# A change to a kernel

A Trainium2 kernel in raw Bass. Each change is traced through the code before it is run; then its result is given, and at the end why.

## The inputs

The reference program's inputs, by name, type and shape:

~~~text
x: float32 [8, 128, 512]
ctx_4096: float32 [8, 128, 512]
g_xattn: float32 [2]
g_ffn: float32 [2]
L0_xattn_Wq: float32 [512, 4096]
L0_xattn_Wk: float32 [512, 1024]
L0_xattn_Wv: float32 [512, 1024]
L0_xattn_Wo: float32 [4096, 512]
L0_xattn_q_norm_w: float32 [128]
L0_xattn_k_norm_w: float32 [128]
L0_ffn_w_gate: float32 [1376, 512]
L0_ffn_w_up: float32 [1376, 512]
L0_ffn_w_down: float32 [512, 1376]
L1_ffn_router_w: float32 [512, 16]
L1_ffn_router_b: float32 [16]
L1_ffn_router_bias: float32 [16]
L1_ffn_ew1: float32 [16, 512, 128]
L1_ffn_eb1: float32 [16, 128]
L1_ffn_ew2: float32 [16, 512, 128]
L1_ffn_eb2: float32 [16, 128]
L1_ffn_ew3: float32 [16, 128, 512]
L1_ffn_eb3: float32 [16, 512]
L1_ffn_sw1: float32 [512, 256]
L1_ffn_sb1: float32 [256]
L1_ffn_sw2: float32 [512, 256]
L1_ffn_sb2: float32 [256]
L1_ffn_sw3: float32 [256, 512]
L1_ffn_sb3: float32 [512]
~~~

## The kernel

This version passes the check below. Parts that the changes do not touch are left out, as marked.

~~~python
from contextlib import ExitStack
import concourse.bass as bass
from concourse import mybir
F32 = mybir.dt.float32
F32R = mybir.dt.float32r
ALU = mybir.AluOpType
ACT = mybir.ActivationFunctionType
AX = mybir.AxisListType
BF16 = mybir.dt.bfloat16
I32 = mybir.dt.int32
I8 = mybir.dt.int8
U32 = mybir.dt.uint32
P = 128
D = 512
KC = D // P
NB = 8
G = 8
R = 4
PAIRS = NB // 2
# ... lines 20 to 27 left out
E = 16
EG = 4
TOP = 2
SHARED = 2
BLOCKS = NB * TOP
TILES = BLOCKS + E - 1
TL = 32
# ... lines 35 to 37 left out
CTX_SCALE = float(P) ** -0.5
# ... lines 39 to 44 stand in the diff
        def sb(name, shape, dt=F32):
            return top.enter_context(nc.sbuf_tensor(name, shape, dt))
        def sem(name):
            return top.enter_context(nc.semaphore(name))
        x_sb = sb("x_sb", [P, NB, D])
        ident = sb("ident", [P, P])
# ... lines 51 to 55 left out
        ln_mv = [sb(f"ln_mv{i}", [P, NB, 2]) for i in range(2)]
# ... lines 57 to 59 left out
        router_wr = sb("router_wr", [P, KC, E])
        router_wh = sb("router_wh", [P, KC, E], F32R)
# ... lines 62 to 67 left out
        pos_row = sb("pos_row", [P, P])
# ... lines 69 to 76 left out
        sel = sb("sel", [P, P])
        sel_t = sb("sel_t", [P, TL + 2], F32R)
# ... lines 79 to 81 left out
        place_id = sb("place_id", [P, TOP * NB])
        start = nc.sbuf_base
        at = [start]
        def put(name, shape, dt=F32):
            size = 4
            for n in shape[1:]:
                size *= n
            t = nc.alloc_sbuf_tensor_at(name, shape, dt, offset=at[0])
            at[0] += -(-size // 32) * 32
            return t
# ... lines 92 to 117 left out
        here = at[0]
        ctx_raw = put("ctx_raw", [P, KC, NB * P])
        at[0] = here
# ... lines 121 to 124 left out
        at[0] = start
# ... lines 126 to 139 left out
        tr_end, at[0] = at[0], tr_at
        twice = put("twice", [P, 2, 2 * D], I32)
        whole = put("whole", [P, 2, 2 * D], I8)
        at[0] = tr_end
        stage_at = at[0]
        at[0] = stage_at - NB * P * 4
        gate_t = put("gate_t", [P, NB * P], F32R)
        at[0] = gu_at
        s_raw = put("s_raw", [P, SHARED, EW])
        at[0] = gu_at - 2 * EW * 4
        weights_at = at[0]
        y_back = put("y_back", [P, NB, TOP * D])
        at[0] = stage_at
# ... lines 153 to 168 stand in the diff
        at[0] += 2 * D * 4 + 2 * D * 4
        bias_t = put("bias_t", [P, EW // 2], F32R)
        inner_at = at[0]
# ... lines 172 to 177 stand in the diff
        at[0] = weights_at
        weights = put("weights", [P, max(moved) + EW])
        at[0] = inner_at
        iq = put("iq", [P, CH, NB * P], F32R)
        silu_gate = put("silu_gate", [P, 2, D])
        at[0] = inner_at
        at[0] = gu_at + SHARED * EW * 4
        e12_hi = put("e12_hi", [P, 2, 2 * KC, P], F32R)
        e12_lo = put("e12_lo", [P, 2, 2 * KC, P], F32R)
        at[0] = inner_at + 2 * SHARED * 2 * D * 4
# ... lines 188 to 190 left out
        e_h = put("e_h", [P, 2, D])
        h_hi = put("h_hi", [P, SHARED, 2, D], F32R)
        h_lo = put("h_lo", [P, SHARED, 2, D], F32R)
        logits_t = put("logits_t", [E, 2, 4 * P])
        here = at[0]
        at[0] = inner_at
        block_w = put("block_w", [P, 2, 2 * D])
        at[0] = inner_at + 2 * SHARED * 2 * D * 4
        y_rows = put("y_rows", [P, 2, D])
        at[0] = e_h_at + 2 * D * 4
        diagonal = put("diagonal", [P, len(PE_TILES) * TOP, P])
        at[0] = here
        r_score, r_masked, r_work, r_rest, r_both, slot = (
            put(n, [P, NB, E]) for n in ("r_score", "r_masked", "r_work", "r_rest", "r_both", "slot"))
        here = at[0]
# ... lines 206 to 223 stand in the diff
        g_silu = put("g_silu", [P, 2, P])
        g_ht = put("g_ht", [P, 2, P])
        bank = [top.enter_context(nc.psum_tensor(f"bank{i}", [P, 512], F32)) for i in range(8)]
        ln_rows = [first_rows, moe_rows]
# ... lines 228 to 235 left out
        x_loaded = [sem(f"x_loaded{i}") for i in range(PAIRS)]
# ... lines 237 to 240 left out
        ctx_loaded = [sem(f"ctx_loaded{i}") for i in range(PAIRS)]
# ... lines 242 to 247 left out
        ln_transposed = [sem(f"ln_transposed{i}") for i in range(2)]
        ln_hi_ready = [sem(f"ln_hi_ready{i}") for i in range(2)]
        ln_lo_ready = [sem(f"ln_lo_ready{i}") for i in range(2)]
# ... lines 251 to 272 left out
        s_loaded = sem("s_loaded")
# ... lines 274 to 282 stand in the diff
        x_rows_turned, x_cols_ready = sem("x_rows_turned"), sem("x_cols_ready")
        g_done, g_silu_ready, g_ht_ready = sem("g_done"), sem("g_silu_ready"), sem("g_ht_ready")
        block_w_ready = sem("block_w_ready")
# ... lines 286 to 292 stand in the diff
        wd_hi_ready = sem("wd_hi_ready")
# ... lines 294 to 306 left out
        context_done = sem("context_done")
# ... lines 308 to 315 stand in the diff
        e_lo_ready = sem("e_lo_ready")
# ... lines 317 to 319 left out
        h_hi_ready = sem("h_hi_ready")
        h_lo_ready = sem("h_lo_ready")
# ... lines 322 to 334 stand in the diff
            return eng.matmul(out_ap, a_hi, b_hi, start=False, stop=stop)
        def ln_bank(s, i):
            if s == 0 and NB // 2 <= i < NB:
                return bank[i - 2]
            return bank[6 + i % 2] if s == 0 and NB <= i < 2 * NB else bank[2 * s + i % 2]
        shared_order = ((0, 0), (1, 0), (0, 1), (1, 1))
# ... lines 341 to 366 left out
        def _(sp):
# ... lines 368 to 373 left out
            def load_group(g):
                first = isinstance(g, int)
# ... lines 376 to 436 left out
            def load_weights(first, last):
                for e in range(first, last):
                    at_w = moved[e] if e < 2 else e * EW
                    sp.dma_start(weights[:, at_w:at_w + EW], r_w[e, :, :]).then_inc(weights_loaded, 16)
# ... lines 441 to 449 left out
            load_weights(0, 1)
            load_weights(7, 14)
            sp.wait_ge(x2_ready, 2 * NB)
# ... lines 453 to 469 stand in the diff
            sp.wait_ge(stored, 16 * NB)
        @block.gpsimd
        def _(pool):
            pool.memset(ident[:, :], 0.0).then_inc(consts_ready, 1)
# ... lines 474 to 479 left out
            def routing_maps():
# ... lines 481 to 490 left out
                pool.memset(first_step[:, E:E + 1], float(TL)).then_inc(maps_ready, 1)
# ... lines 492 to 494 left out
                pool.memset(sel[:, :], 0.0).then_inc(maps_ready, 1)
# ... lines 496 to 571 left out
            def gu_low(c, j, width):
                pool.wait_ge(gu_hi_ready, c + 1)
                pool.tensor_tensor(gu_lo[:, j, :, :, 0:width].rearrange("p a c n -> p (a c) n"),
                                   gu_raw[:, j, :, :, 0:width].rearrange("p a c n -> p (a c) n"),
                                   gu_hi[:, j, :, :, 0:width].bitcast(F32).rearrange("p a c n -> p (a c) n"),
                                   ALU.subtract).then_inc(gu_lo_ready, 1)
            def wd_low(c, j, width):
                pool.wait_ge(wd_hi_ready, c + 1)
                dst = bass.ds(c, 1)
                pool.tensor_tensor(wd_lo[0:width, dst, :].rearrange("p a n -> p (a n)"), wd_raw[0:width, j, :],
                                   wd_hi[0:width, dst, :].rearrange("p a n -> p (a n)").bitcast(F32),
                                   ALU.subtract).then_inc(wd_lo_ready, 1)
# ... lines 584 to 591 left out
            for t in range(3, NB):
# ... lines 593 to 601 stand in the diff
                                   e12_hi[:, e, :, :].bitcast(F32).rearrange("p c n -> p (c n)"),
                                   ALU.subtract).then_inc(e_lo_ready, 1)
            def outer_low(e):
                pool.wait_ge(e_hi_ready, SHARED + e + 1)
                pool.tensor_tensor(e3_lo[:, e, :], s_raw[:, e, 2 * D:EW], e3_hi[:, e, :].bitcast(F32),
                                   ALU.subtract).then_inc(e_lo_ready, 1)
# ... lines 608 to 615 left out
            def hidden_low(n):
                pool.wait_ge(h_hi_ready, n + 1)
                e, half = shared_order[n]
                pool.tensor_tensor(h_lo[:, e, half, :], e_h[:, n % 2, :], h_hi[:, e, half, :].bitcast(F32),
                                   ALU.subtract).then_inc(h_lo_ready, 1)
# ... lines 621 to 623 left out
            pool.wait_ge(ln_transposed[0], 3 * NB)
            pool.memset(first_rows[:, :, :], 0.0).then_inc(gate_step, 1)
# ... lines 626 to 632 stand in the diff
            pool.wait_ge(gate_step, 4)
# ... lines 634 to 645 stand in the diff
                pool.wait_ge(y_rows_ready, j + 1)
                pool.indirect_dma_start(y_dram[:, :], bass.IndirectOffsetOnAxis(ap=place_i[:, j:j + 1], axis=0),
                                        y_rows[:, j % 2, :], None, bounds_check=TOP * NB * P - 1, oob_is_err=False)\
                    .then_inc(y_stored[j % 2], 16)
            for j in range(4):
                gather(j)
            pool.wait_ge(tokens_ready, 2)
# ... lines 653 to 658 left out
        def _(act):
            def ln_high(i, dst, s=0):
                act.wait_ge(ln_transposed[s], i + 1)
                act.activation(dst, ln_bank(s, i)[:, :].rearrange("p (c n) -> p c n", c=KC), ACT.Copy)\
                   .then_inc(ln_hi_ready[s], 1)
            def wkv_high(g):
                act.wait_ge(wkv_loaded, g * 16 + 16)
                act.wait_ge(kv_done, g * (2 * PAIRS))
                act.activation(wkv_hi[:, :, :], wkv_raw[:, :, :], ACT.Copy).then_inc(wkv_hi_ready, 1)
            def wq_high(g):
                act.wait_ge(wq_loaded, g * 16 + 16)
                act.wait_ge(q_done, g * (2 * PAIRS))
                for h in range(R):
                    cols = slice(h * HD, h * HD + HD)
                    act.activation(wq_hi[:, :, cols], wq_raw[:, :, cols], ACT.Copy).then_inc(wq_hi_ready, 1)
            def wo_high(g):
                act.wait_ge(wo_loaded, g * 16 + 16)
                act.wait_ge(y_done, g * NB)
                for h in range(R):
                    act.activation(wo_hi[:, h, :], wo_raw[:, h, :], ACT.Copy).then_inc(wo_hi_ready, 1)
# ... lines 679 to 826 left out
            def outer_high(e):
                act.activation(e3_hi[:, e, :], s_raw[:, e, 2 * D:EW], ACT.Copy).then_inc(e_hi_ready, 1)
            def silu_of(n):
                e, half = shared_order[n]
                act.wait_ge(h_done, 2 * n + 1)
                if n >= 2:
                    act.wait_ge(h_lo_ready, n - 1)
                act.activation(e_h[:, n % 2, :], inner_bank(n, 0)[:, :], ACT.Silu, bias=b12[:, e, 0:1]).then_inc(silu_ready, 1)
            def hidden_high(n):
                e, half = shared_order[n]
                act.wait_ge(h_ready, n + 1)
                act.activation(h_hi[:, e, half, :], e_h[:, n % 2, :], ACT.Copy).then_inc(h_hi_ready, 1)
            def shared_rows(t):
                act.wait_ge(e_done, t + 1)
# ... lines 841 to 847 stand in the diff
# ... lines 848 to 859 left out
            def copy_logits(half):
                act.wait_ge(router_done, half + 1)
                act.activation(logits_t[:, half, :], route_bank[half][0:E, :], ACT.Copy).then_inc(logits_copied, 1)
            for s in range(NB + 3):
# ... lines 864 to 869 left out
# ... lines 870 to 876 stand in the diff
                        act.wait_ge(context_done, s - 1)
                    act.activation(sim[:, :], bank[6][:, 0:P], ACT.Exp, bias=sim_bias[:, :], scale=CTX_SCALE,
                                   accum_out=sim_sum[:, :]).then_inc(sim_exp, 1)
# ... lines 880 to 895 left out
            act.activation(gate_rows_of[:, :, 0:2, 0:E].bitcast(F32R),
                           gate_rows_of[:, :, 2, 0:E].unsqueeze(2).broadcast_to([P, NB, 2, E]), ACT.Copy)\
               .then_inc(gate_step, 1)
            hidden_high(2)
# ... lines 900 to 907 stand in the diff
# ... lines 908 to 910 left out
# ... lines 911 to 917 stand in the diff
# ... lines 918 to 924 left out
            def take_y(j):
                act.wait_ge(r_done, j + 1)
                if j >= 2:
                    act.wait_ge(y_stored[j % 2], 16 * (j // 2))
                act.activation(y_rows[:, j % 2, :], bank[6 + j % 2][:, :], ACT.Copy).then_inc(y_rows_ready, 1)
# ... lines 930 to 932 left out
            for j in range(TILES):
                if j + 1 < TILES:
                    routed_silu(j + 1)
# ... lines 936 to 941 stand in the diff
                act.wait_ge(sum_copied, n + 1)
                act.dma_start(out[t, :, :], x_sb[:, t, :]).then_inc(stored, 16)
        @block.vector
        def _(dve):
            def ln_stats_of(i, t, s=0):
                dve.bn_stats(ln_stats[s][:, i % NB, :], x_sb[:, t, :]).then_inc(ln_stat[s], 1)
                dve.wait_ge(ln_stat[s], 3 * i + 1)
                dve.bn_aggr(ln_mv[s][:, i % NB, :], ln_stats[s][:, i % NB, :]).then_inc(ln_stat[s], 1)
                dve.wait_ge(ln_stat[s], 3 * i + 2)
                dve.tensor_scalar(ln_var[s][:, i % NB, :], ln_mv[s][:, i % NB, 1:2], LN_EPS, None, ALU.add)\
# ... lines 952 to 962 stand in the diff
                dve.tensor_tensor(lo, ln_bank(s, i)[:, :].rearrange("p (c n) -> p c n", c=KC), hi.bitcast(F32),
                                  ALU.subtract).then_inc(ln_lo_ready[s], 1)
# ... lines 965 to 970 left out
            def k_norm(pair):
# ... lines 972 to 974 left out
                for i in range(4):
                    dve.tensor_tensor_reduce(k_junk[:, i, :], k_rows[:, i, :], k_rows[:, i, :], 1.0 / HD, 0.0, ALU.mult,
                                             ALU.add, k_ss[:, i:i + 1]).then_inc(k_ss_ready, 1)
                dve.wait_ge(k_ss_ready, pair * 4 + 4)
                dve.tensor_scalar(k_var[:, :], k_ss[:, :], RMS_EPS, None, ALU.add).then_inc(k_var_ready, 1)
# ... lines 980 to 1202 left out
            def step(ins):
                steps[0] += 1
                ins.then_inc(router_step, 1)
                dve.wait_ge(router_step, steps[0])
# ... lines 1207 to 1282 left out
            def router_choice():
                step(dve.tensor_scalar(r_low[:, :, :], r_above[:, :, :], EG_KEPT - 0.5, LOW, ALU.is_gt, ALU.mult))
                step(dve.tensor_tensor(by_group(r_masked), by_group(r_score), spread(r_low[:, :, :], E // EG), ALU.add))
                first_of_largest(r_masked[:, :, :], E, r_work[:, :, :], r_pick[:, 0, :, :], pick_order[:, 0:NB])
                step(dve.scalar_tensor_tensor(out=r_rest[:, :, :], in0=r_pick[:, 0, :, :], scalar=LOW,
# ... lines 1288 to 1299 stand in the diff
                                              in1=pos_row[:, 0:E], op0=ALU.min, op1=ALU.add))
                step(dve.tensor_scalar(sel_from[:, :], first_step[:, 0:E], token_id[:, 0:1], None, ALU.is_le))
                for col in (0, 32):
                    dve.scalar_tensor_tensor(out=sel[:, col:col + E], in0=first_step[:, 1:E + 1], scalar=token_id[:, 0:1],
                                             in1=sel_from[:, :], op0=ALU.is_gt, op1=ALU.mult).then_inc(sel_step, 1)
            def places():
                step(dve.tensor_tensor(slot[:, :, :], start_slot[:, :].unsqueeze(1).broadcast_to([P, NB, E]),
                                       bank[6][:, 0:NB * E].rearrange("p (t e) -> p t e", e=E), ALU.add))
                step(dve.tensor_tensor(r_mult[:, :, :, :], r_pick[:, :, :, :],
                                       slot[:, :, :].unsqueeze(1).broadcast_to([P, TOP, NB, E]), ALU.mult))
                step(dve.tensor_reduce(dest[:, :].rearrange("p (c t) -> p c t", c=TOP), r_mult[:, :, :, :], AX.X, ALU.add))
                step(dve.tensor_scalar(dest_block[:, :], dest[:, :], 0.5 - P / 2, 1.0 / P, ALU.add, ALU.mult))
# ... lines 1312 to 1348 stand in the diff
                step(dve.tensor_tensor(r_mult[:, :, :, :], r_pick[:, :, :, :],
                                       gates[:, :, :].unsqueeze(1).broadcast_to([P, TOP, NB, E]), ALU.mult))
                step(dve.tensor_reduce(slot_gates[:, :].rearrange("p (c t) -> p c t", c=TOP), r_mult[:, :, :, :], AX.X,
                                       ALU.add))
            def hidden(n):
                e, half = shared_order[n]
                dve.wait_ge(silu_ready, n + 1)
# ... lines 1356 to 1365 stand in the diff
            def routed_hidden(j):
# ... lines 1367 to 1369 left out
                dve.scalar_tensor_tensor(out=g_ht[:, j % 2, :], in0=bank[j % 2][:, P:2 * P], scalar=block_b[:, 1, j:j + 1],
                                         in1=g_silu[:, j % 2, :], op0=ALU.add, op1=ALU.mult).then_inc(g_ht_ready, 1)
            def take_weights(j):
# ... lines 1373 to 1378 left out
                at_w = dve.value_load(offset_i[0:1, j:j + 1], min_val=0, max_val=max(moved))
# ... lines 1380 to 1386 stand in the diff
                dve.wait_ge(e_done, NB)
                for t in PE_TILES:
                    for c in range(TOP):
                        col = c * NB + t
                        dve.tensor_scalar(diagonal[:, PE_TILES.index(t) * TOP + c, :], ident[:, :],
# ... lines 1392 to 1399 stand in the diff
            take_logits(0)
# ... lines 1401 to 1403 left out
            router_groups()
# ... lines 1405 to 1419 stand in the diff
                routed_hidden(j)
                if j + 2 < TILES:
# ... lines 1422 to 1431 left out
        def _(pe):
            pe.wait_ge(consts_ready, 6)
# ... lines 1434 to 1440 stand in the diff
                half = i // 2
# ... lines 1442 to 1465 left out
            def kv_half(g, p, half):
                pair = g * PAIRS + p
                first = isinstance(pair, int) and pair == 0 and half == 0
                if half == 0:
                    if p == 0:
                        pe.wait_ge(wkv_lo_ready, 1 if first else 2 * g + 2)
# ... lines 1472 to 1664 left out
            def context(t):
# ... lines 1666 to 1669 left out
                pe.matmul(bank[7][:, :], sim[:, :], ctx_rows[:, t % 2, :], start=True, stop=True)\
# ... lines 1671 to 1677 stand in the diff
                    pe.wait_ge(silu_ready, 1)
# ... lines 1679 to 1689 left out
            def inner_part(n, i, chunks=range(KC)):
                e, half = shared_order[n]
                if i == 0 and 0 in chunks:
                    pe.wait_ge(e_lo_ready, e + 1)
                    if n >= 2:
                        pe.wait_ge(h_ready, n - 1)
                tok = slice(half * D, half * D + D)
                for k in chunks:
                    mm = three(pe, inner_bank(n, i)[:, :], e12_hi[:, e, i * KC + k, :], e12_lo[:, e, i * KC + k, :],
                               xt_hi[:, k, tok], xt_lo[:, k, tok], k == 0, k == KC - 1)
                if KC - 1 in chunks:
                    mm.then_inc(h_done, 1)
            def outer(t):
                half, tok = t // 4, slice(t % 4 * P, t % 4 * P + P)
                if t % 4 == 0:
                    pe.wait_ge(e_lo_ready, 2 * SHARED)
                    pe.wait_ge(h_lo_ready, 2 * half + 2)
# ... lines 1707 to 1713 stand in the diff
                if t < 2:
                    pe.wait_ge(gate_step, 8)
                pe.matmul(bank[4 + t % 2][:, :], gate_t[:, t * P:t * P + P], bias_t[:, 2 * P:EW // 2],
                          start=False, stop=True).then_inc(e_done, 1)
            def turn_gates():
# ... lines 1719 to 1721 left out
                for t in range(NB):
# ... lines 1723 to 1729 stand in the diff
                for back in range(1, NB + 1):
# ... lines 1731 to 1749 stand in the diff
                pe.matmul(bank[6][0:1, 0:TL], expert_at[0:E, :], sel_t[0:E, 0:TL].bitcast(F32), start=True,
                          stop=True)
                pe.matmul(bank[6][0:1, TL:2 * TL], block_at[0:E, 0:1], sel_t[0:E, 0:TL].bitcast(F32), start=True,
# ... lines 1753 to 1758 stand in the diff
                    pe.wait_ge(x_cols_ready, j - 1)
# ... lines 1760 to 1766 stand in the diff
# ... lines 1767 to 1791 left out
            for s in range(NB + 2):
# ... lines 1793 to 1810 left out
                if s == NB - 1:
                    pe.wait_ge(down_cut, 4 * (NB - 1) + 2)
                    inner_part(0, 0, range(0, 2))
                if s == NB:
# ... lines 1815 to 1838 stand in the diff
            pe.wait_ge(logits_ready, 2)
# ... lines 1840 to 1853 stand in the diff
            def load_offset(j):
                at_weights.append(pe.value_load(offset_i[0:1, j:j + 1], min_val=0, max_val=max(moved)))
                at_cols.append(pe.value_load(offset_i[0:1, TL + j:TL + j + 1], min_val=0, max_val=min(j, BLOCKS - 1) * D))
# ... lines 1857 to 1862 left out
            for j in range(TILES):
# ... lines 1864 to 1868 left out
                if j + 4 < TILES:
# ... lines 1870 to 1879 stand in the diff
                mm.then_inc(summed, 1)
def kernel(**inputs):
# ... lines 1882 to 1924 left out
    rows_dram = nc.dram_tensor("rows_dram", (NB * P, D), F32, kind="Internal").ap()
    y_dram = nc.dram_tensor("y_dram", (TOP * NB * P, D), F32, kind="Internal").ap()
    build(nc, rows_dram=rows_dram, y_dram=y_dram, out=out, **args)
    r = run_bass_kernel_spmd(nc, [arrays], core_ids=[0])
    return r.results[0]["out"]
~~~

## The check

Each version is built for the chip and then run in the instruction-level simulator with its race detector on. The run must end, and the outputs must be finite and agree with the reference within bounds. A version can fail by a data race, a semaphore race, a deadlock, NaN or inf, wrong values, a read of memory that it has not written, or a refusal by the build. The simulator fills memory that was never written with NaN and refuses most reads of bytes that still belong to an earlier tile. The race detector takes semaphore waits and drains, with what follows from them, as order. Queue order serves between TensorE's matmuls and transposes, except in the row-tile case below; on another engine it does not order a compute instruction's write after an earlier compute instruction's read, whatever the distance. It also counts as data races, when nothing orders them, two engines on one PSUM bank and 32-partition quadrant, reads included; two matmuls from different row tiles of one tiling mode into one bank and quadrant; and two Pool instructions in which different Q7 cores both read or both write the same 16 partitions, the cores being counted from each operand's start partition. A wait on an engine's compute instruction covers its earlier compute instructions. Most reads of SBUF or PSUM bytes last written under another tensor's name are refused, padding included.

## Change 1, to the kernel above

~~~diff
--- before.py
+++ after.py
@@ -39,6 +39,7 @@
 LOW = -3.0e38
 EG_KEPT = 2
 PE_TILES = (2, 5)
+LOADS = ((0, 1), (1, 1), (2, 2), (4, 2), (6, 1), (7, 1))
 def build(nc, x, ctx, ctx_t, g_xattn, g_ffn, wq, wkv, wo, q_w, k_w, w_gate, w_up, w_down, router_w, router_b,
           router_bias, s_w, s_b12, r_w, e_b, rows_dram, y_dram, out):
     with ExitStack() as top:
@@ -153,16 +154,12 @@
         ctx_rows = put("ctx_rows", [P, 2, D])
         ctx_cols = put("ctx_cols", [P, 2, KC, P])
         q3 = put("q3", [P, KC, P])
-        sim = put("sim", [P, P])
         rows_at = at[0]
         bias_raw = put("bias_raw", [P, EW // 2])
         at[0] = rows_at
-        moe_rows = put("moe_rows", [P, 2, D])
-        sim_max, sim_bias = put("sim_max", [P, 1]), put("sim_bias", [P, 1])
-        sim_sum, sim_inv = put("sim_sum", [P, 1]), put("sim_inv", [P, 1])
+        moe_rows = put("moe_rows", [P, 3, D])
         at[0] = stage_at
         at_pos = put("at_pos", [P, TOP * NB, P], F32R)
-        at_token = put("at_token", [P, TOP * NB, BLOCKS + TL], F32R)
         at[0] = stage_at
         x_rows = put("x_rows", [P, 4, D])
         expert_1_at = at[0]
@@ -172,6 +169,8 @@
         expert_0_at = inner_at + SHARED * 2 * D * 4
         at[0] = start
         x_cols = put("x_cols", [P, BLOCKS * D])
+        at[0] = start + 12 * D * 4
+        first_x_rows = put("first_x_rows", [P, 4, D])
         at[0] = start + 8 * D * 4
         s_rows = put("s_rows", [P, 4, D])
         moved = [(expert_0_at - weights_at) // 4, (expert_1_at - weights_at) // 4]
@@ -206,18 +205,24 @@
         at[0] = here - 5 * NB * E * 4
         at_block = put("at_block", [P, TOP * NB, BLOCKS])
         at[0] = here
+        sim = put("sim", [P, P])
+        at[0] = here
         r_pick = put("r_pick", [P, TOP, NB, E])
         r_mult = put("r_mult", [P, TOP, NB, E])
         r_gmax, r_above, r_low = (put(n, [P, NB, EG]) for n in ("r_gmax", "r_above", "r_low"))
         r_over, r_same = (put(n, [P, NB, EG, EG]) for n in ("r_over", "r_same"))
         r_stat = put("r_stat", [P, NB])
         pick_order = put("pick_order", [P, TOP * NB])
+        sim_max, sim_bias = put("sim_max", [P, 1]), put("sim_bias", [P, 1])
+        sim_sum, sim_inv = put("sim_sum", [P, 1]), put("sim_inv", [P, 1])
+        at[0] -= 4 * 32
         start_slot, start_block, sel_from = (put(n, [P, E]) for n in ("start_slot", "start_block", "sel_from"))
         first_step = put("first_step", [P, E + 1])
         slots_before = put("slots_before", [P, E, E])
         dest, dest_block, dest_pos, dest_step = (put(n, [P, TOP * NB]) for n in ("dest", "dest_block", "dest_pos",
                                                                                  "dest_step"))
-        at[0] = expert_1_at + 4 * D * 2
+        at[0] = inner_at
+        at_token = put("at_token", [P, TOP * NB, BLOCKS + TL], F32R)
         at_step = put("at_step", [P, TOP * NB, TL])
         at[0] = e_h_at
         block_b = put("block_b", [P, 2, TL])
@@ -274,9 +279,9 @@
         weights_loaded = sem("weights_loaded")
         bias_step = sem("bias_step")
         diagonal_ready, summed, sum_copied = sem("diagonal_ready"), sem("summed"), sem("sum_copied")
-        rows_stored = [sem(f"rows_stored{i}") for i in range(2)]
+        rows_stored = [sem(f"rows_stored{i}") for i in range(3)]
         maps_ready = sem("maps_ready")
-        chosen_ready, ranks_done, sel_step = (sem(n) for n in ("chosen_ready", "ranks_done", "sel_step"))
+        rank_step, sel_step = (sem(n) for n in ("rank_step", "sel_step"))
         offset_ready = sem("offset_ready")
         places_ready, tokens_done, tokens_ready = sem("places_ready"), sem("tokens_done"), sem("tokens_ready")
         x_rows_loaded = [sem(f"x_rows_loaded{i}") for i in range(4)]
@@ -286,7 +291,7 @@
         gate_step = sem("gate_step")
         r_done, y_rows_ready = sem("r_done"), sem("y_rows_ready")
         y_stored = [sem(f"y_stored{i}") for i in range(2)]
-        y_loaded = [sem(f"y_loaded{i}") for i in range(PAIRS)]
+        y_loaded = [sem(f"y_loaded{i}") for i in range(len(LOADS))]
         r_added = sem("r_added")
         gu_hi_ready = sem("gu_hi_ready")
         gu_lo_ready = sem("gu_lo_ready")
@@ -308,8 +313,7 @@
         x3_ready = sem("x3_ready")
         router_done = sem("router_done")
         logits_ready = sem("logits_ready")
-        router_w_hi = sem("router_w_hi")
-        router_w_ready = sem("router_w_ready")
+        router_w_step = sem("router_w_step")
         router_step = sem("router_step")
         router_exp = sem("router_exp")
         e_hi_ready = sem("e_hi_ready")
@@ -322,13 +326,27 @@
         e_done = sem("e_done")
         e_rows_ready = sem("e_rows_ready")
         e_added = sem("e_added")
-        e_direct = sem("e_direct")
         logits_copied = sem("logits_copied")
         logits_turned = sem("logits_turned")
         moe_small_loaded = sem("moe_small_loaded")
         silu_gate_ready = [sem(f"silu_gate_ready{i}") for i in range(2)]
         inter_ready = [sem(f"inter_ready{i}") for i in range(2)]
         dve_tiles = [t for t in range(NB) if t not in PE_TILES]
+        def rows_of(j):
+            return (first_x_rows if j < 4 else x_rows)[:, j % 4, :]
+        def rows_are_stored(eng):
+            for i in range(3):
+                eng.wait_ge(rows_stored[i], 16 * len(range(i, NB, 3)))
+        def load_y(eng, some):
+            for i in range(2):
+                eng.wait_ge(y_stored[i], 16 * ((TILES + 1 - i) // 2))
+            for n in some:
+                t, count = LOADS[n]
+                eng.dma_start(y_back[:, t:t + count, :],
+                              y_dram[t * TOP * P:(t + count) * TOP * P, :].rearrange("(t p c) n -> p t (c n)", t=count, c=TOP))\
+                   .then_inc(y_loaded[n], 16)
+        def load_of(t):
+            return max(n for n, (first, _) in enumerate(LOADS) if first <= t)
         def three(eng, out_ap, a_hi, a_lo, b_hi, b_lo, start, stop):
             eng.matmul(out_ap, a_lo, b_hi, start=start, stop=False)
             eng.matmul(out_ap, a_hi, b_lo, start=False, stop=False)
@@ -453,17 +471,12 @@
             load_weights(14, E)
             sp.wait_ge(e_lo_ready, 2 * SHARED)
             load_weights(2, 4)
+            sp.wait_ge(ln_transposed[1], NB)
+            rows_are_stored(sp)
+            load_weights(1, 2)
             sp.wait_ge(h_done, 4 * SHARED)
             load_weights(4, 7)
-            sp.wait_ge(tokens_done, 1)
-            load_weights(1, 2)
-            for i in range(2):
-                sp.wait_ge(y_stored[i], 16 * ((TILES + 1 - i) // 2))
-            for t in range(NB):
-                if t >= 4:
-                    sp.wait_ge(y_loaded[t % 4], 16)
-                sp.dma_start(y_back[:, t, :], y_dram[t * TOP * P:(t + 1) * TOP * P, :].rearrange("(p c) n -> p (c n)", c=TOP))\
-                  .then_inc(y_loaded[t % 4], 16)
+            load_y(sp, range(0, len(LOADS), 2))
             for n, t in enumerate(dve_tiles):
                 sp.wait_ge(r_added, TOP * (n + 1))
                 sp.dma_start(out[t, :, :], x_sb[:, t, :]).then_inc(stored, 16)
@@ -593,9 +606,9 @@
                 ln_root(NB + t)
             wd_low(0, 0, P)
             chunks(pool, next_low)
-            pool.wait_ge(router_w_hi, 1)
+            pool.wait_ge(router_w_step, 1)
             pool.tensor_tensor(router_wl[:, :, :], router_wr[:, :, :], router_wh[:, :, :].bitcast(F32),
-                               ALU.subtract).then_inc(router_w_ready, 1)
+                               ALU.subtract).then_inc(router_w_step, 1)
             def inner_low(e):
                 pool.wait_ge(e_hi_ready, e + 1)
                 pool.tensor_tensor(e12_lo[:, e, :, :].rearrange("p c n -> p (c n)"), s_raw[:, e, 0:2 * D],
@@ -626,7 +639,7 @@
             pool.wait_ge(gate_step, 1)
             pool.memset(gate_rows_of[:, :, 0:2, E:SELF], 1.0).then_inc(gate_step, 1)
             hidden_low(1)
-            pool.wait_ge(chosen_ready, 1)
+            pool.wait_ge(rank_step, 1)
             pool.wait_ge(gate_step, 2)
             pool.tensor_tensor(gate_rows_of[:, :, 2, 0:E], chosen_b[:, 0:NB, :], r_score[:, :, :], ALU.mult)\
                 .then_inc(gate_step, 1)
@@ -634,12 +647,10 @@
             pool.tensor_tensor(gate_rows_of[:, :, 2, 0:E], gate_rows_of[:, :, 2, 0:E], gate_rows_of[:, :, 0, 0:E],
                                ALU.subtract).then_inc(gate_step, 1)
             hidden_low(2)
-            hidden_low(3)
             pool.wait_ge(tokens_ready, 1)
-            for i in range(2):
-                pool.wait_ge(rows_stored[i], 8 * NB)
+            rows_are_stored(pool)
             def gather(j):
-                pool.indirect_dma_start(x_rows[:, j % 4, :], None, rows_dram[:, :],
+                pool.indirect_dma_start(rows_of(j), None, rows_dram[:, :],
                                         bass.IndirectOffsetOnAxis(ap=token_i[:, j:j + 1], axis=0))\
                     .then_inc(x_rows_loaded[j % 4], 16)
             def scatter(j):
@@ -841,7 +852,7 @@
                 act.activation(s_rows[:, t, :], bank[4 + t % 2][:, :], ACT.Copy, scale=gate_rows[:, 3:4])\
                    .then_inc(e_rows_ready, 1)
             act.wait_ge(moe_small_loaded, 16 * 7)
-            act.activation(router_wh[:, :, :], router_wr[:, :, :], ACT.Copy).then_inc(router_w_hi, 1)
+            act.activation(router_wh[:, :, :], router_wr[:, :, :], ACT.Copy).then_inc(router_w_step, 1)
             act.activation(bias_t[:, :], bias_raw[:, :], ACT.Copy).then_inc(bias_step, 1)
             def down_whole(t):
                 cols = slice(t % 2 * D, t % 2 * D + D)
@@ -870,7 +881,7 @@
                 if 0 <= s - 3 < NB:
                     t = s - 3
                     ln_high(t, xt_hi[:, :, t * P:t * P + P], 1)
-                    act.dma_start(rows_dram[t * P:t * P + P, :], moe_rows[:, t % 2, :]).then_inc(rows_stored[t % 2], 16)
+                    act.dma_start(rows_dram[t * P:t * P + P, :], moe_rows[:, t % 3, :]).then_inc(rows_stored[t % 3], 16)
                 if 0 <= s - 1 < NB:
                     act.wait_ge(sim_bias_ready, s)
                     if s >= 2:
@@ -900,8 +911,7 @@
             for half in range(2):
                 act.wait_ge(gate_step, 6)
                 act.activation(gate_t[:, half * D:half * D + D], bank[half][:, :], ACT.Copy).then_inc(gate_step, 1)
-            for i in range(2):
-                act.wait_ge(rows_stored[i], 8 * NB)
+            rows_are_stored(act)
             shared_rows(0)
             shared_rows(1)
             silu_of(3)
@@ -911,7 +921,7 @@
             def take_x_cols(j):
                 act.wait_ge(x_rows_turned, j + 1)
                 if j == 8:
-                    act.wait_ge(e_added, 4)
+                    act.wait_ge(e_added, NB)
                 act.activation(x_cols[:, j * D:j * D + D], bank[2 + j % 2][:, :], ACT.Copy)\
                    .then_inc(x_cols_ready, 1)
             def routed_silu(j):
@@ -936,6 +946,7 @@
                 if j + 2 < BLOCKS:
                     take_x_cols(j + 2)
                 take_y(j)
+            load_y(act, range(1, len(LOADS), 2))
             for n, t in enumerate(PE_TILES):
                 act.wait_ge(summed, n + 1)
                 act.activation(x_sb[:, t, :], bank[n][:, :], ACT.Copy).then_inc(sum_copied, 1)
@@ -952,11 +963,12 @@
                    .then_inc(ln_stat[s], 1)
             def ln_rows_of(i, t, s=0):
                 dve.wait_ge(ln_rstd_ready[s], i + 1)
-                if i >= 2:
-                    dve.wait_ge(ln_transposed[s], i - 1)
+                ring = 2 if s == 0 else 3
+                if i >= ring:
+                    dve.wait_ge(ln_transposed[s], i + 1 - ring)
                     if s == 1:
-                        dve.wait_ge(rows_stored[i % 2], 16 * (i // 2))
-                dve.tensor_scalar(ln_rows[s][:, i % 2, :], x_sb[:, t, :], ln_mv[s][:, i % NB, 0:1],
+                        dve.wait_ge(rows_stored[i % 3], 16 * (i // 3))
+                dve.tensor_scalar(ln_rows[s][:, i % ring, :], x_sb[:, t, :], ln_mv[s][:, i % NB, 0:1],
                                   ln_rstd[s][:, i % NB, :], ALU.subtract, ALU.mult).then_inc(ln_row_ready[s], 1)
             def ln_low(i, hi, lo, s=0):
                 dve.wait_ge(ln_hi_ready[s], i + 1)
@@ -1288,12 +1300,13 @@
                                               in1=r_masked[:, :, :], op0=ALU.mult, op1=ALU.add))
                 first_of_largest(r_rest[:, :, :], E, r_work[:, :, :], r_pick[:, 1, :, :], pick_order[:, NB:TOP * NB])
                 dve.tensor_tensor(chosen_b[:, 0:NB, :], r_pick[:, 0, :, :], r_pick[:, 1, :, :], ALU.add)\
-                    .then_inc(chosen_ready, 1)
-            def step_ranges():
-                dve.wait_ge(ranks_done, 1)
+                    .then_inc(rank_step, 1)
+            def start_slots():
+                dve.wait_ge(rank_step, 2)
                 step(dve.tensor_tensor(slots_before[:, :, :], tri[:, :, :],
                                        bank[6][:, NB * E:NB * E + E].unsqueeze(1).broadcast_to([P, E, E]), ALU.mult))
                 step(dve.tensor_reduce(start_slot[:, :], slots_before[:, :, :], AX.X, ALU.add))
+            def step_ranges():
                 step(dve.tensor_scalar(start_block[:, :], start_slot[:, :], 0.5 - P / 2, 1.0 / P, ALU.add, ALU.mult))
                 step(dve.tensor_scalar(start_block[:, :], start_block[:, :], ROUND, ROUND, ALU.add, ALU.subtract))
                 step(dve.scalar_tensor_tensor(out=first_step[:, 0:E], in0=start_block[:, :], scalar=float(BLOCKS - 1),
@@ -1312,37 +1325,39 @@
                 step(dve.tensor_scalar(dest_block[:, :], dest_block[:, :], ROUND, ROUND, ALU.add, ALU.subtract))
                 step(dve.scalar_tensor_tensor(out=dest_pos[:, :], in0=dest_block[:, :], scalar=-float(P), in1=dest[:, :],
                                               op0=ALU.mult, op1=ALU.add))
-                take_selection()
-                step(dve.scalar_tensor_tensor(out=dest_step[:, :], in0=dest_block[:, :], scalar=float(E),
-                                              in1=pick_order[:, :], op0=ALU.add, op1=ALU.subtract))
                 dve.wait_ge(x3_ready, NB)
-                for i in range(2):
-                    dve.wait_ge(rows_stored[i], 8 * NB)
+                rows_are_stored(dve)
                 dve.wait_ge(ln_transposed[1], NB)
                 step(dve.tensor_tensor(at_block[:, :, :], pos_row[:, 0:BLOCKS].unsqueeze(1).broadcast_to([P, TOP * NB, BLOCKS]),
                                        dest_block[:, :].unsqueeze(2).broadcast_to([P, TOP * NB, BLOCKS]), ALU.is_equal))
-                step(dve.tensor_tensor(at_step[:, :, :], pos_row[:, 0:TL].unsqueeze(1).broadcast_to([P, TOP * NB, TL]),
-                                       dest_step[:, :].unsqueeze(2).broadcast_to([P, TOP * NB, TL]), ALU.is_equal))
                 for c in range(TOP):
                     some = slice(c * NB, c * NB + NB)
                     dve.tensor_tensor(at_token[:, some, 0:BLOCKS], at_block[:, some, :],
                                       token_id[:, :].unsqueeze(2).broadcast_to([P, NB, BLOCKS]), ALU.mult)\
                         .then_inc(places_ready, 1)
-                    dve.tensor_tensor(at_token[:, some, BLOCKS:BLOCKS + TL], at_step[:, some, :],
-                                      place_id[:, some].unsqueeze(2).broadcast_to([P, NB, TL]), ALU.mult)\
-                        .then_inc(places_ready, 1)
                     dve.tensor_tensor(at_pos[:, some, :], pos_row[:, :].unsqueeze(1).broadcast_to([P, NB, P]),
                                       dest_pos[:, some].unsqueeze(2).broadcast_to([P, NB, P]), ALU.is_equal)\
                         .then_inc(places_ready, 1)
+            def step_places():
+                step(dve.scalar_tensor_tensor(out=dest_step[:, :], in0=dest_block[:, :], scalar=float(E),
+                                              in1=pick_order[:, :], op0=ALU.add, op1=ALU.subtract))
+                step(dve.tensor_tensor(at_step[:, :, :], pos_row[:, 0:TL].unsqueeze(1).broadcast_to([P, TOP * NB, TL]),
+                                       dest_step[:, :].unsqueeze(2).broadcast_to([P, TOP * NB, TL]), ALU.is_equal))
+                dve.tensor_tensor(at_token[:, :, BLOCKS:BLOCKS + TL], at_step[:, :, :],
+                                  place_id[:, :].unsqueeze(2).broadcast_to([P, TOP * NB, TL]), ALU.mult)\
+                    .then_inc(places_ready, 1)
             def take_selection():
                 dve.wait_ge(sel_step, 3)
-                dve.tensor_copy(sel_t[:, :], bank[7][:, 0:TL + 2]).then_inc(sel_step, 1)
+                dve.tensor_copy(sel_t[:, :], bank[6][:, 4 * TL + P:5 * TL + P + 2]).then_inc(sel_step, 1)
             def take_tokens():
                 dve.wait_ge(tokens_done, 1)
                 dve.tensor_copy(token_i[:, :], bank[7][:, 64:64 + BLOCKS]).then_inc(tokens_ready, 1)
-                dve.wait_ge(tokens_done, 2)
+            def take_places():
+                dve.wait_ge(tokens_done, 3)
                 dve.tensor_scalar(place_i[:, :], bank[7][:, 64 + BLOCKS:64 + BLOCKS + TL], float(NOWHERE), None, ALU.add)\
                     .then_inc(tokens_ready, 1)
+            def take_offsets():
+                dve.wait_ge(tokens_done, 2)
                 dve.tensor_copy(offset_i[:, :], bank[6][0:1, 0:2 * TL]).then_inc(offset_ready, 1)
             def gate_slots():
                 step(dve.tensor_scalar(gates[:, :, :], r_score[:, :, :], gate_rows[:, 3:4], None, ALU.mult))
@@ -1356,10 +1371,15 @@
                 dve.wait_ge(h_done, 2 * n + 2)
                 dve.scalar_tensor_tensor(out=e_h[:, n % 2, :], in0=inner_bank(n, 1)[:, :], scalar=b12[:, e, 1:2],
                                          in1=e_h[:, n % 2, :], op0=ALU.add, op1=ALU.mult).then_inc(h_ready, 1)
+            def hidden_low(n):
+                e, half = shared_order[n]
+                dve.wait_ge(h_hi_ready, n + 1)
+                dve.tensor_tensor(h_lo[:, e, half, :], e_h[:, n % 2, :], h_hi[:, e, half, :].bitcast(F32),
+                                  ALU.subtract).then_inc(h_lo_ready, 1)
             def add_shared(t):
                 dve.wait_ge(e_done, t + 1)
                 dve.scalar_tensor_tensor(out=x_sb[:, t, :], in0=bank[4 + t % 2][:, :], scalar=gate_rows[:, 3:4],
-                                         in1=x_sb[:, t, :], op0=ALU.mult, op1=ALU.add).then_inc(e_direct, 1)
+                                         in1=x_sb[:, t, :], op0=ALU.mult, op1=ALU.add).then_inc(e_added, 1)
             def add_shared_rows(t):
                 dve.wait_ge(e_rows_ready, t + 1)
                 dve.tensor_tensor(x_sb[:, t, :], s_rows[:, t, :], x_sb[:, t, :], ALU.add).then_inc(e_added, 1)
@@ -1380,7 +1400,7 @@
                 dve.tensor_copy(block_w[:, j % 2, :], weights[:, bass.ds(at_w, 2 * D)]).then_inc(block_w_ready, 1)
             def take_biases():
                 dve.wait_ge(tokens_done, 2)
-                dve.wait_ge(h_lo_ready, 3)
+                dve.wait_ge(h_lo_ready, 4)
                 dve.tensor_copy(block_b[:, :, :].rearrange("p c n -> p (c n)"), bank[6][:, P:P + 2 * TL])\
                     .then_inc(offset_ready, 1)
             def gate_diagonals():
@@ -1392,8 +1412,8 @@
                                           slot_gates[:, col:col + 1], None, ALU.mult).then_inc(diagonal_ready, 1)
             def add_routed(c, t):
                 n = TOP * dve_tiles.index(t) + c
-                dve.wait_ge(y_loaded[t % 4], 16 * (t // 4 + 1))
-                dve.wait_ge(r_added, n) if c else dve.wait_ge(e_added, t + 1) if t < 4 else dve.wait_ge(e_direct, t - 3)
+                dve.wait_ge(y_loaded[load_of(t)], 16)
+                dve.wait_ge(r_added, n) if c else dve.wait_ge(e_added, NB)
                 dve.scalar_tensor_tensor(out=x_sb[:, t, :], in0=y_back[:, t, c * D:c * D + D],
                                          scalar=slot_gates[:, c * NB + t:c * NB + t + 1], in1=x_sb[:, t, :],
                                          op0=ALU.mult, op1=ALU.add).then_inc(r_added, 1)
@@ -1405,15 +1425,21 @@
             hidden(1)
             router_choice()
             hidden(2)
+            start_slots()
+            places()
             step_ranges()
-            places()
+            take_tokens()
             hidden(3)
-            take_tokens()
+            take_selection()
+            take_offsets()
+            hidden_low(3)
+            step_places()
             take_biases()
+            take_places()
+            add_shared(4)
+            add_shared(5)
             take_weights(0)
             take_weights(1)
-            add_shared(4)
-            add_shared(5)
             add_shared(6)
             add_shared(7)
             for j in range(TILES):
@@ -1434,7 +1460,7 @@
             def turn_rows(i, s=0):
                 pe.wait_ge(ln_row_ready[s], i + 1)
                 for c in range(KC):
-                    mm = pe.transpose(ln_bank(s, i)[:, c * P:c * P + P], ln_rows[s][:, i % 2, c * P:c * P + P],
+                    mm = pe.transpose(ln_bank(s, i)[:, c * P:c * P + P], ln_rows[s][:, i % (2 if s == 0 else 3), c * P:c * P + P],
                                       ident[:, :])
                 mm.then_inc(ln_transposed[s], 1)
             def kv_tile(pair, p, i, halves=False):
@@ -1671,7 +1697,7 @@
                   .then_inc(context_done, 1)
             def route(half):
                 pe.wait_ge(ln_lo_ready[1], 4 * half + 4)
-                pe.wait_ge(router_w_ready, 1)
+                pe.wait_ge(router_w_step, 2)
                 if half == 0:
                     pe.wait_ge(down_cut, 4 * (NB - 2) + 2)
                 else:
@@ -1707,7 +1733,7 @@
                 if 2 <= t < 6:
                     pe.wait_ge(e_rows_ready, t - 1)
                 if t >= 6:
-                    pe.wait_ge(e_direct, t - 5)
+                    pe.wait_ge(e_added, t - 5)
                 for e in range(SHARED):
                     three(pe, bank[4 + t % 2][:, :], h_hi[:, e, half, tok], h_lo[:, e, half, tok], e3_hi[:, e, :],
                           e3_lo[:, e, :], e == 0, False)
@@ -1723,7 +1749,7 @@
                     mm = pe.transpose(bank[t // 4][:, t % 4 * P:t % 4 * P + P], rows[:, t, :], ident[:, :])
                 mm.then_inc(gate_step, 1)
             def rank_tokens():
-                pe.wait_ge(chosen_ready, 1)
+                pe.wait_ge(rank_step, 1)
                 width = (NB + 1) * E
                 pe.matmul(bank[6][:, 0:width], before_t[:, :], chosen_b[:, :, :].rearrange("p t e -> p (t e)"),
                           start=True, stop=False)
@@ -1731,19 +1757,20 @@
                     mm = pe.matmul(bank[6][:, back * E:width], ones_b[:, :],
                                    chosen_b[:, 0:NB + 1 - back, :].rearrange("p t e -> p (t e)"), start=False,
                                    stop=(back == NB))
-                mm.then_inc(ranks_done, 1)
+                mm.then_inc(rank_step, 1)
             def turn_selection():
                 pe.wait_ge(sel_step, 2)
-                pe.transpose(bank[7][:, 0:TL + 2], sel[0:TL + 2, :], ident[0:TL + 2, 0:TL + 2])\
+                pe.transpose(bank[6][:, 4 * TL + P:5 * TL + P + 2], sel[0:TL + 2, :], ident[0:TL + 2, 0:TL + 2])\
                     .then_inc(sel_step, 1)
             def gather_tokens():
+                for c in range(TOP):
+                    pe.wait_ge(places_ready, 2 * c + 2)
+                    for q in range(c * NB, c * NB + NB):
+                        mm = pe.matmul(bank[7][:, 64:64 + BLOCKS], at_pos[:, q, :], at_token[:, q, 0:BLOCKS],
+                                       start=(q == 0), stop=(q == TOP * NB - 1))
+                mm.then_inc(tokens_done, 1)
+            def gather_offsets():
                 pe.wait_ge(sel_step, 4)
-                for c in range(TOP):
-                    pe.wait_ge(places_ready, 3 * c + 3)
-                    for q in range(c * NB, c * NB + NB):
-                        mm = pe.matmul(bank[7][:, 64:64 + BLOCKS + TL], at_pos[:, q, :], at_token[:, q, :], start=(q == 0),
-                                       stop=(q == TOP * NB - 1))
-                mm.then_inc(tokens_done, 1)
                 for i in range(2):
                     pe.matmul(bank[6][:, P + i * TL:P + i * TL + TL], bias_t[:, i * P:i * P + P], sel_t[:, 0:TL],
                               start=True, stop=True)
@@ -1753,6 +1780,13 @@
                           stop=False)
                 pe.matmul(bank[6][0:1, TL:2 * TL], block_at[0:1, 1:2], pos_row[0:1, 0:TL], start=False,
                           stop=True).then_inc(tokens_done, 1)
+            def gather_places():
+                pe.wait_ge(places_ready, 2 * TOP + 1)
+                pe.wait_ge(tokens_ready, 1)
+                for q in range(TOP * NB):
+                    mm = pe.matmul(bank[7][:, 64 + BLOCKS:64 + BLOCKS + TL], at_pos[:, q, :],
+                                   at_token[:, q, BLOCKS:BLOCKS + TL], start=(q == 0), stop=(q == TOP * NB - 1))
+                mm.then_inc(tokens_done, 1)
             def turn_x_rows(j):
                 pe.wait_ge(x_rows_loaded[j % 4], 16 * (j // 4 + 1))
                 if j >= 2:
@@ -1760,7 +1794,7 @@
                 else:
                     pe.wait_ge(h_ready, 2 * SHARED)
                 for c in range(KC):
-                    mm = pe.transpose(bank[2 + j % 2][:, c * P:c * P + P], x_rows[:, j % 4, c * P:c * P + P], ident[:, :])
+                    mm = pe.transpose(bank[2 + j % 2][:, c * P:c * P + P], rows_of(j)[:, c * P:c * P + P], ident[:, :])
                 mm.then_inc(x_rows_turned, 1)
             def routed_inner(j):
                 if j < BLOCKS:
@@ -1815,24 +1849,23 @@
                     inner_part(0, 0, range(3, KC))
                 if s == NB + 1:
                     pe.wait_ge(ln_hi_ready[0], 3 * NB)
-                    inner_part(0, 1, range(0, 2))
+                    inner_part(0, 1)
+                    pe.wait_ge(ln_lo_ready[1], NB - 1)
+                    inner_part(1, 0, range(0, 1))
                 if 0 <= s - 2 < NB:
                     if s - 2 >= 2:
                         pe.wait_ge(ln_lo_ready[1], s - 3)
                     turn_rows(s - 2, 1)
                 if 0 <= s - 1 < NB:
                     context(s - 1)
-            inner_part(0, 1, range(2, KC))
-            pe.wait_ge(ln_lo_ready[1], NB - 1)
-            inner_part(1, 0, range(0, 1))
+            inner_part(1, 0, range(1, 2))
             turn_logits(0)
-            inner_part(1, 0, range(1, 2))
+            inner_part(1, 0, range(2, KC))
             route(1)
-            inner_part(1, 0, range(2, 3))
+            pe.wait_ge(ln_lo_ready[1], NB)
+            inner_part(1, 1, range(0, 1))
             turn_logits(1)
-            inner_part(1, 0, range(3, KC))
-            pe.wait_ge(ln_lo_ready[1], NB)
-            inner_part(1, 1)
+            inner_part(1, 1, range(1, KC))
             inner_part(2, 0)
             inner_part(2, 1)
             inner_part(3, 0)
@@ -1840,14 +1873,17 @@
             pe.wait_ge(bias_step, 3)
             rank_tokens()
             inner_part(3, 1)
-            turn_selection()
             turn_gates()
             outer(0)
             outer(1)
             outer(2)
             gather_tokens()
+            turn_selection()
             outer(3)
-            for t in range(4, NB):
+            gather_offsets()
+            outer(4)
+            gather_places()
+            for t in range(5, NB):
                 outer(t)
             pe.wait_ge(offset_ready, 1)
             at_weights, at_cols = [], []
@@ -1870,10 +1906,10 @@
                     load_offset(j + 4)
             for n, t in enumerate(PE_TILES):
                 pe.wait_ge(diagonal_ready, TOP * (n + 1))
-                pe.wait_ge(e_added, t + 1) if t < 4 else pe.wait_ge(e_direct, t - 3)
+                pe.wait_ge(e_added, NB)
                 pe.wait_ge(r_done, TILES)
                 pe.matmul(bank[n][:, :], ident[:, :], x_sb[:, t, :], start=True, stop=False)
-                pe.wait_ge(y_loaded[t % 4], 16 * (t // 4 + 1))
+                pe.wait_ge(y_loaded[load_of(t)], 16)
                 for c in range(TOP):
                     mm = pe.matmul(bank[n][:, :], diagonal[:, n * TOP + c, :], y_back[:, t, c * D:c * D + D], start=False,
                                    stop=(c == TOP - 1))
~~~

### Trace

1. Hunks in order.
- `LOADS` added; `sim`, `sim_max`..`sim_inv` and `at_token` moved; `moe_rows` grows to 3 slots; `first_x_rows` added at `start + 12*D*4`; `at_step` moved to `inner_at`.
- Semaphores: `rows_stored` x3, `y_loaded` x6, `rank_step` and `router_w_step` merged, `e_direct` folded into `e_added`.
- Helpers `rows_of`, `rows_are_stored`, `load_y`, `load_of`.
- SP: expert 1 loads earlier; y loads split between SP and ACT.
- Pool: `hidden_low(3)` goes to DVE; first four gathers retargeted.
- ACT: `t % 3` row stores, `e_added` NB at j == 8.
- DVE: ring of 3; `places` split; new call order.
- PE: selection turned into bank 6, token/offset/place gathers split, inner parts moved earlier.

2. Bytes at `stage_at`: `ctx_rows` 0..4096, `ctx_cols` ..8192, `q3` ..10240, `moe_rows` 10240..16384. `x_rows` is 0..8192, expert 1 starts at 8192, and `bias_t` starts at 8192+8192 = 16384. Does the third row slot reach `bias_t`? It ends exactly at 16384, so no. `bias_raw` still shares its start with `moe_rows`.

3. Expert 1 takes 3*D*4 = 6144 bytes if EW is 3D (`s_raw[..., 2*D:EW]` gives a D-wide part): 8192..14336, over `q3` and `moe_rows`. SP waits `ln_transposed[1]` NB and `rows_are_stored`. The second covers the row DMAs and the first covers the transposes; PE's earlier context work precedes them on the TensorE queue. The old tenants `at_token` and `at_step` are gone from there, so the load may come early.

4. Row ring: `rows_stored[i]` totals are 3, 3, 2 stores. i=3 waits `ln_transposed` 1 and 16 on slot 0; i=7 waits `ln_transposed` 5 and 32 on slot 1, after rows 1 and 4. The next store on a semaphore cannot start before its row is written, so partial counts from two DMAs cannot mix. The Trainium skill's warning about two DMAs in flight on one semaphore is met.

5. `at_token` 16*48*4 = 3072 at `inner_at`, then `at_step` 2048 up to 5120. Expert 0 sits at +8192. `block_w` covers 0..8192: can `take_weights(0)` overwrite them too soon? `take_places` before it waits `tokens_done` 3, raised after `gather_places`, which itself waited `places_ready` 5, the last reader of `at_step`. Both PE reads and DVE's own earlier read are covered. The former `iq` is read before x3 exists, and `places` waits `x3_ready` NB.

6. `sim` at `here` lies over `r_pick`. `router_choice` writes `r_pick` after the logits of all tiles, which follow context(7). The `sim_*` scalars lie over `start_slot` and `start_block`, written only after `rank_step` 2. Does `iq` (CH*4096 bytes) reach `here` while `sim` is live? Lines 188 to 190 and CH are left out; with two 4096-byte pieces there, `here` is about `inner_at` + 52224, room for 12 chunks. Not decided by printed lines.

7. `first_x_rows` is `start` + 24576..32768, the place of `x_cols` 12..15. Gathers wait `tokens_ready` 1, after `gather_tokens` on PE, hence after `inner_part(3, 1)`. `take_x_cols(12)` waits `x_rows_turned` 13, past the four reads. `s_rows` ends at 24576. Gathers 4 onward use `x_rows` over `at_pos`; Pool waits `tokens_ready` 2, which follows `gather_places`.

8. `e_added` now mixes two kinds of increment. `outer(6)` waits 1 and `outer(7)` waits 2, meaning `add_shared(4)` and `(5)`. Could `add_shared_rows` meet them? All are DVE's, and the printed order from `hidden(1)` to the tile loop has no `add_shared_rows`, so 4 and 5 come first. The j == 8 wait for NB then needs 4, 5, 6, 7 plus four row adds, the last of which the old wait for 4 already required.

9. `h_lo_ready` now has increments from Pool (0, 1, 2) and DVE (3). Could the fourth stand in for an earlier one? DVE's needs `h_hi_ready` 4, hence `silu_of(3)`, which waited 2, met by Pool's 0 and 1. Waits for 4 (`outer(4)`, `take_biases`) need all. `block_b` over `e_h` slot 0 thus follows Pool's `hidden_low(2)`. No wait for exactly 3 remains.

10. Banks 6 and 7. `rank_tokens` fills bank 6 columns 0..144; `start_slots` and `places` read it with completed steps; `step_ranges` then raises `sel_step` to 2. `turn_selection` writes 256..290, DVE copies on 3 and raises 4, and `gather_offsets` waits 4. So there is no engine overlap in bank 6. Bank 7: `gather_tokens`, `take_tokens`, then `gather_places` waits `tokens_ready` 1; its start=True clears bits over the bank, but those tokens were already copied. `take_places` reads on 3, before DVE's routed work lets PE reuse bank 7.

11. Circular waits: DVE `take_tokens` now precedes `hidden(3)`. It needs `gather_tokens`, after outer(0), (1), (2). Those need `h_lo_ready` 2, `gate_step` 8 (Pool, ACT, PE) and `e_rows_ready` 1, and ACT runs `shared_rows(0)`, `(1)` before `silu_of(3)`. `places_ready` 4 comes before `take_tokens`. Then `hidden(3)`, `take_selection`, `take_offsets` (PE past outer(3), `e_rows_ready` 2), `hidden_low(3)`, which frees outer(4), then `step_places` and `gather_places`. The chain runs through.

12. PE at s = 9 now finishes `inner_part(0, 1)`, waits `ln_lo_ready[1]` 7 and starts `inner_part(1, 0)` before `turn_rows(7, 1)`. Row 6 uses bank 2 and row 7 bank 3; `inner_part(1, 1)` still waits `ln_lo_ready` 8. ACT takes row 6 at its s = 9 without needing row 7. The chunk also needs `e_lo_ready` 2; the ACT line that starts it is left out, as is `inner_bank`, so this stays a small risk.

13. y loads: SP takes (0,1), (2,2), (6,1); ACT takes (1,1), (4,2), (7,1): all eight tiles once. `load_of(3)` = 2, `load_of(5)` = 3, right. The rearranged source has row t*256 + 2p + c, matching `y_back`. Both issuers wait `y_stored` 256 and 240, after all uses of weights. `rank_step` (DVE then PE) and `router_w_step` (ACT then Pool) are chains with ordered increments.

14. No printed line fails. The riskiest new access is `block_w` over `at_token` and `at_step`, closed by `dve.wait_ge(tokens_done, 3)`. Residual doubt sits in `sim`'s new address and the early `inner_part(1, 0)`. The forecast is a pass.

Verdict before the run: it passes the check (chance of passing: 77 in 100).

### Result

The version passed the check.

## Why change 1 passed

A near version failed with a data race:

~~~text
RaceCondition: Single-core race (core 0)
WRITE(block_b_158) without proper synchronization with prior op READ(e_h_119) which is Pool instruction #240, but this WRITE is only synchronized with Pool instructions through #239.
Prior Instruction I-665 :  PL TensorTensor wait:S[h_hi_ready]>=3 out=[dt.float32r@h_lo_121_set+512:[[2048, 128], [1, 512]]] in=[dt.float32@e_h_119_set:[[1024, 128], [1, 512]], dt.float32@h_hi_120_set+512:[[2048, 128], [1, 512]]] op=AluOpType.subtract  update:S[h_lo_ready]++1
Current Instruction I-4175 : DVE TensorCopy wait:S[h_lo_ready]>=3 out=[dt.float32@block_b_158_set:[[64, 128], [1, 64]]] in=[dt.float32@bank6_set+128:[[512, 128], [1, 64]]]  update:S[offset_ready]++1
~~~

From that version to this one:

~~~diff
--- before.py
+++ after.py
@@ -170,4 +170,6 @@
         at[0] = start
         x_cols = put("x_cols", [P, BLOCKS * D])
+        at[0] = start + 12 * D * 4
+        first_x_rows = put("first_x_rows", [P, 4, D])
         at[0] = start + 8 * D * 4
         s_rows = put("s_rows", [P, 4, D])
@@ -331,4 +333,6 @@
         inter_ready = [sem(f"inter_ready{i}") for i in range(2)]
         dve_tiles = [t for t in range(NB) if t not in PE_TILES]
+        def rows_of(j):
+            return (first_x_rows if j < 4 else x_rows)[:, j % 4, :]
         def rows_are_stored(eng):
             for i in range(3):
@@ -647,5 +651,5 @@
             rows_are_stored(pool)
             def gather(j):
-                pool.indirect_dma_start(x_rows[:, j % 4, :], None, rows_dram[:, :],
+                pool.indirect_dma_start(rows_of(j), None, rows_dram[:, :],
                                         bass.IndirectOffsetOnAxis(ap=token_i[:, j:j + 1], axis=0))\
                     .then_inc(x_rows_loaded[j % 4], 16)
@@ -1397,5 +1401,5 @@
             def take_biases():
                 dve.wait_ge(tokens_done, 2)
-                dve.wait_ge(h_lo_ready, 3)
+                dve.wait_ge(h_lo_ready, 4)
                 dve.tensor_copy(block_b[:, :, :].rearrange("p c n -> p (c n)"), bank[6][:, P:P + 2 * TL])\
                     .then_inc(offset_ready, 1)
@@ -1791,5 +1795,5 @@
                     pe.wait_ge(h_ready, 2 * SHARED)
                 for c in range(KC):
-                    mm = pe.transpose(bank[2 + j % 2][:, c * P:c * P + P], x_rows[:, j % 4, c * P:c * P + P], ident[:, :])
+                    mm = pe.transpose(bank[2 + j % 2][:, c * P:c * P + P], rows_of(j)[:, c * P:c * P + P], ident[:, :])
                 mm.then_inc(x_rows_turned, 1)
             def routed_inner(j):
~~~

The place that could most easily break is `block_b`, put at `e_h_at`, so it lies over `e_h[:, 0, :]`. Change 1 gives `h_lo_ready` two producers: Pool keeps `hidden_low` 0, 1 and 2, and `hidden_low(3)` moves to DVE. In `take_biases` the line `dve.wait_ge(h_lo_ready, 4)` keeps the overwrite behind every reader of `e_h`. Four increments exist in all, so a value of 4 includes Pool's third.

The near version waits for 3. DVE's own increment can count towards that, so 3 no longer implies that Pool's `hidden_low(2)` has finished. Its message says this: I-4175, the `TensorCopy` into `block_b`, waits `S[h_lo_ready]>=3`, while I-665, the Pool `TensorTensor` reading `e_h` after `h_hi_ready` 3, is Pool #240, and the write is ordered only through #239. Before the change all the increments were Pool's, so 3 named the third subtraction.

The rule is the detector's, shown by the message: a wait orders only those increments that it cannot be met without. The other differing lines move the first four gathers to `first_x_rows`; the message does not concern them.

On a chip. No chip run of this version is shown, and a pass in the simulator leaves that open.

The trace in hindsight. The forecast was right, and step 9 decided it: it found the mixed producers and closed them with the wait for 4 and `block_b` over `e_h` slot 0.



Steps 3 (EW), 6 (CH, lines 188 to 190) and 12 (`inner_bank`, the `e_lo_ready` line) rested on left-out lines or a guess. The pass settles their doubts for the simulator: `sim`'s new address and the early `inner_part(1, 0)` raised no error.

To carry over. When a change moves one of a semaphore's increments to another engine, recheck every wait below the full total: the count may no longer name which producer has finished, as `h_lo_ready` 3 did not cover Pool's last read of `e_h`.
